# A change to a kernel

A Trainium2 kernel in raw Bass. Each change is traced through the code before it is run; then its result is given, and at the end why.

## The inputs

From the reference program:

~~~python
kernel_name = 'mk_decoder_preln_d1_seqx_r8_9f3df1'
~~~

The reference program's inputs, by name, type and shape:

~~~text
x: float32 [16, 64, 512]
ctx_4096: float32 [16, 64, 512]
L0_attn_Wq: float32 [4096, 512]
L0_attn_bq: float32 [4096]
L0_attn_Wk: float32 [1024, 512]
L0_attn_bk: float32 [1024]
L0_attn_Wv: float32 [1024, 512]
L0_attn_bv: float32 [1024]
L0_attn_Wo: float32 [512, 4096]
L0_attn_M: float32 [8, 128, 128]
L0_attn_z: float32 [8, 128]
L0_xattn_Wq: float32 [512, 4096]
L0_xattn_Wk: float32 [512, 512]
L0_xattn_Wv: float32 [512, 512]
L0_xattn_Wo: float32 [4096, 512]
L0_ffn_router_weight: float32 [64, 512]
L0_ffn_router_bias: float32 [64]
L0_ffn_expert_bias: float32 [64, 512]
~~~

## The kernel

This version passes the check below. Parts that the changes do not touch are left out, as marked.

~~~python
import concourse.bass as bass
from concourse import mybir
from contextlib import ExitStack
def decoder_layer(
    nc: bass.Bass,
    x_in: bass.AP,
    ctx_in: bass.AP,
    attn_Wq: bass.AP,
    attn_bq: bass.AP,
    attn_Wo: bass.AP,
    attn_M: bass.AP,
    attn_z: bass.AP,
# ... lines 13 to 20 left out
):
# ... lines 22 to 25 left out
    AX = mybir.AxisListType.X
    P = 128
    B, S, D = x_in.shape
    NT = B * S // P
# ... lines 30 to 32 left out
    H = attn_Wq.shape[0] // P
    MH = attn_M.shape[0]
    GREP = H // MH
    KV = x_Wk.shape[1] // P
    GH = H // KV
    NE = router_w.shape[0]
# ... lines 39 to 41 left out
    assert (NT, KC, H, MH, KV, GH, NE) == (8, 4, 32, 8, 4, 8, 64)
# ... lines 43 to 53 left out
    keys_dram = nc.dram_tensor("keys_dram", (KV, 2, P, NTOK), F, kind="Internal").ap()
    vals_dram = nc.dram_tensor("vals_dram", (2, NTOK, KV * P), F, kind="Internal").ap()
    q_dram = nc.dram_tensor("q_dram", (KV, NT, P, GH // 2, 2 * P), F, kind="Internal").ap()
    ctx = ExitStack()
    with ctx:
# ... lines 59 to 105 left out
        oT = sb("oT", [P, 2, GH, P], R)
        k_ring = sb("k_ring", [P, 4, 2, P])
        v_ring = sb("v_ring", [P, 2, 2, 2, P], R)
        m1 = sb("m1", [P, HALF])
# ... lines 110 to 112 left out
        bank = [ctx.enter_context(nc.psum_tensor(f"bank{i}", [P, 512], F)) for i in range(8)]
# ... lines 114 to 116 left out
        wo = regA[:, :, :].rearrange("p a (h n) -> p a h n", h=GH)
# ... lines 118 to 121 left out
        q_ring = qbuf[:, 2048:4096].rearrange("p (r j b h s) -> p r j b h s", r=2, j=GH // 2, b=2, h=2)
# ... lines 123 to 150 left out
        wo_raw = raw16[:, :].rearrange("p (h n) -> p h n", h=GH)
# ... lines 152 to 177 left out
        top = wq_flat[:, 15 * NE:16 * NE].rearrange("p (r w n) -> p r w n", r=2, w=4)
        last_meanvar, last_vareps, last_rstd = top[:, 1, 1, 4:6], top[:, 1, 1, 6:7], top[:, 1, 1, 7:8]
# ... lines 180 to 193 left out
        tr_used = sem("tr_used")
        mm_done = sem("mm_done")
        mm_act = sem("mm_act")
# ... lines 197 to 226 left out
        t_lo = sem("t_lo")
        wo_hi = sem("wo_hi")
        wo_lo = sem("wo_lo")
# ... lines 230 to 232 left out
        q_done = sem("q_done")
        q_copied = sem("q_copied")
        q_summed = sem("q_summed")
# ... lines 236 to 261 left out
        e_max_ready = sem("e_max_ready")
# ... lines 263 to 281 left out
        tr_order += [(kind, m) for m in range(EARLY, MH) for kind in ("mem", "wo")]
        tr_order += [("latent", t) for t in range(NT)]
# ... lines 284 to 290 left out
        mm_order += [("vlat", t) for t in range(NT)]
        def tr(kind, i):
            return tr_order.index((kind, i))
        def mm(kind, i):
            return mm_order.index((kind, i))
        def mm_act_count(k):
            return sum(kind != "query" for kind, _ in mm_order[:k + 1])
        def mm_dve_count(k):
            return sum(kind in ("query", "memwo") for kind, _ in mm_order[:k + 1])
        def tr_bank(k):
            kind, i = tr_order[k]
            if kind in ("mem", "wo"):
                return bank[(5, 6)[kind == "wo"]] if i < EARLY else bank[kind == "wo"]
            if kind in ("ctx", "latent"):
                return bank[i % 2]
            return bank[(kind, i) == ("x", 0) or (kind == "wqa" and i < NT - 1)]
        def mm_bank(k):
# ... lines 308 to 313 stand in the diff
        FOLD_BUFFER = (2, 0, 1, 2, 0, 1, 0, 1)
        def fold_raw(m):
            r = FOLD_BUFFER[m]
            return woa_third if r == 2 else woa_raw[:, r, :, :, :]
        def x_rows(t):
            if t == 2:
# ... lines 320 to 335 left out
        KPAIRS = KV // 2
        PAIRS = KPAIRS + KV * GH // 2
        LEAD = KPAIRS + 4
        def pair_of(g, t):
            return 4 * g + LEAD + (t + 1) // 2
# ... lines 341 to 344 left out
        def follows(p, n):
            return not isinstance(p, int) or p >= n
        def kv_count(slot, n):
            return 16 * len([j for j in range(n) if j % 3 == slot])
# ... lines 349 to 352 left out
        def _(sp):
# ... lines 354 to 380 left out
            for m in range(1, MH):
                if m < 3:
                    sp.wait_ge(tr_done, tr("ctx", 4 * m - 1) + 1)
# ... lines 384 to 386 left out
            sp.wait_ge(tr_done, tr("mem", EARLY - 1) + 1)
            sp.dma_start(mem[:, :, :], mem_heads[:, MH // 2:MH, :]).then_inc(mem_loaded, 16)
            sp.wait_ge(tr_done, tr("wo", MH - 1) + 1)
            load_wkv(0, 1)
            sp.dma_start(wo_raw, wo_rows[:, 0:GH, :]).then_inc(wo_loaded, 16)
            def load_pair(p):
                sp.wait_ge(form_lo, 4 * p if follows(p, 3) else 4)
                sp.dma_start(wq_raw[:, :, :], wq_rows[:, :, bass.ds((p - KPAIRS) * (2 * P), 2 * P)])\
                  .then_inc(wq_loaded, 16)
            def store_keys(p):
                for f in range(2):
                    sp.wait_ge(q_summed, 7 * p + (4, 7)[f])
                    sp.dma_start(keys_dram[2 * p:2 * p + 2, 1, :, f * HALF:(f + 1) * HALF].rearrange("h d n -> d h n"),
                                 k_stage[:, f, :, :]).then_inc(q_stored[f], 16)
            def store_pair(g, j, p):
                for f in range(2):
                    sp.wait_ge(q_summed, 7 * p + (4, 7)[f])
# ... lines 404 to 422 left out
            for p in range(LEAD):
# ... lines 424 to 437 left out
            sp.wait_ge(q_stored[0], 16 * LEAD)
            def step(g, t, last, first_step=False):
# ... lines 440 to 454 left out
                if t == 1 and not last:
                    sp.wait_ge(wo_lo, 8 * g + 8)
                    sp.dma_start(wo_raw, wo_rows[:, bass.ds(8 * g + 8, GH), :]).then_inc(wo_loaded, 16)
                if first_step:
                    load_pair(LEAD + 2)
                if has_pair(g, t):
                    p = pair_of(g, t)
                    if t % 2 == 0:
                        store_pair(g + (LEAD - KPAIRS + t // 2) // 4, (t // 2) % 4, p)
                    elif has_pair(g, t + 4):
# ... lines 465 to 482 left out
            for t in range(1, NT):
                step(KV - 1, t, True)
                if t >= 4:
                    store(t - 4)
                if t == 1:
                    sp.wait_ge(wo_lo, KV * GH)
# ... lines 489 to 499 left out
        def _(pool):
# ... lines 501 to 513 left out
            for m in range(MH):
# ... lines 515 to 519 left out
                if 2 <= m < MH - 2:
                    pool.wait_ge(tr_done, tr("wo", m - 2) + 1)
# ... lines 522 to 544 left out
            def scale_expert(e):
                if e >= 2:
                    pool.wait_ge(out_written[e % 2], 16 * (e // 2))
                pool.wait_ge(e_sum_ready, e + 1)
                nc.gpsimd.tensor_tensor(e_out_of(e), e_xn_of(e), top[:, e % 2, 2, 2:3].broadcast_to([P, D]),
                                        ALU.mult).then_inc(e_weighted, 1)
                pool.wait_ge(e_weighted, e + 1)
# ... lines 552 to 558 stand in the diff
                    .then_inc(wo_lo, 1)
            for t in range(1, NT):
                if t >= 3:
                    scale_expert(t - 3)
                if t >= 2:
                    root(NT + t)
                if t < NT - 1:
                    v_low(KV - 1, t + 1)
# ... lines 567 to 570 left out
        def _(pe):
            pe.wait_ge(consts_set, 3)
            def tr_free(k):
                last = max([j for j in range(k) if tr_bank(j) is tr_bank(k)], default=None)
                if last is not None:
                    pe.wait_ge(tr_used, last + 1)
            def mm_free(k):
                last = max([j for j in range(k) if mm_bank(j) is mm_bank(k)], default=None)
                if last is not None:
                    pe.wait_ge(mm_act, mm_act_count(last))
# ... lines 581 to 588 left out
            def product(k, left, right):
# ... lines 590 to 594 left out
                last.then_inc(mm_done, 1)
            def context_transposes(i, tiles=None):
                pe.wait_ge(ctx_loaded[i], 16)
                for t in tiles or (2 * i, 2 * i + 1):
                    transpose_rows(tr("ctx", t), ctx_raw[:, t, :])
# ... lines 600 to 602 left out
                        lambda b, c: srcT(b, c, half * HALF, HALF))
            def values(k, wkv, srcT, t):
                product(k, lambda a, c: srcT(a, c, t * P, P),
                        lambda b, c: wkv(b, 0)[:, c, :])
            def spin(count):
                for i in range(count):
# ... lines 609 to 620 stand in the diff
                for i, (a, b) in enumerate(PARTS):
                    if i == early:
                        pe.wait_ge(wkv_lo, c + 1)
                    if i == 2 * early:
                        pe.wait_ge(tr_used, tr("ctx", t) + 1)
                    last = nc.tensor.matmul(mm_bank(mm("vctx", t))[:, :], ctxT[:, a, c, t * P:(t + 1) * P],
                                            wkv1(b, 0)[:, c, :], start=c == 0 and i == 0,
                                            stop=c == KC - 1 and i == 2)
                if c == KC - 1:
                    last.then_inc(mm_done, 1)
            for t in range(2, NT):
                pe.wait_ge(tr_used, tr("ctx", t) + 1)
                values(mm("vctx", t), wkv1, ctx_cols, t)
                if t < 4:
                    context_transposes(t)
            def memory_wq(m):
                if m % 2 == 0:
                    pe.wait_ge(wqa_loaded[m // 2], 16)
                transpose_rows(tr("wqa", m), wqa_raw[:, m, :])
            def x_transposes(t):
                pe.wait_ge(xn_ready, t + 1)
                transpose_rows(tr("x", t), x_rows(t))
            def memory_transposes(m):
                k = tr("mem", m)
# ... lines 645 to 648 left out
            def wo_transposes(m):
                k = tr("wo", m)
# ... lines 651 to 656 left out
            def memory_weights(m):
                k = mm("memwo", m)
                mm_free(k)
                pe.wait_ge(tr_used, tr("wo", m) + 1)
# ... lines 661 to 663 left out
                last.then_inc(mm_done, 1)
            x_transposes(0)
            pe.wait_ge(wkv_lo, 2 * KC)
            for i in range(NT):
# ... lines 668 to 678 left out
                keys(mm("kctx", i), wkv1, ctx_cols, i // KV, i % KV)
            def memory_query(i):
                tile, quad = divmod(i, 2)
                pe.wait_ge(tr_used, tr("wqa", MH - 1 if i else 3) + 1)
                product(mm("query", i),
# ... lines 684 to 712 left out
            def memory_output(s):
                t, quad = divmod(s, 2)
                pe.wait_ge(sig_lo, s + 1)
                if s < 2:
                    pe.wait_ge(mm_dve, mm_dve_count(mm("memwo", (EARLY, MH)[s] - 1)))
# ... lines 718 to 727 left out
            def latent_transposes(t):
                pe.wait_ge(xn_ready, NT + t + 1)
                transpose_rows(tr("latent", t), xn[:, t % 2, :])
            for i in range(2 * NT + 4):
                memory_step(i)
            pe.wait_ge(wkv_lo, 3 * KC)
            for t in range(4):
                values(mm("vlat", t), wkv2, xn_cols, t)
                if t in (0, 2):
# ... lines 737 to 742 stand in the diff
                    last = nc.tensor.matmul(k_bank[:, :], forms[:, p[1], a, i, c, :], right(b)[:, c, :],
                                            start=j == 0, stop=j == 5)
                last.then_inc(q_done, 1)
            X, Y, Z = bank[2], bank[3], bank[6]
            def product_1(p):
                pe.wait_ge(form_lo, 4 * p[0] + 1)
                if follows(p[0], 1):
                    pe.wait_ge(q_summed, 7 * p[0] - 4)
                pair_product(p, X, A11, lambda b: x_block(0, 0, b))
            def product_6(p):
                pe.wait_ge(form_lo, 4 * p[0] + 4)
                if follows(p[0], 1):
                    pe.wait_ge(q_summed, 7 * p[0] - 1)
                pair_product(p, Y, S2, lambda b: t_block(T2, b))
            def product_2(p):
                if follows(p[0], 1):
                    pe.wait_ge(q_summed, 7 * p[0])
                pair_product(p, Z, A12, lambda b: x_block(1, 0, b))
            def product_7(p):
# ... lines 762 to 770 stand in the diff
                pair_product(p, Z, S4, lambda b: x_block(1, 1, b))
            pe.wait_ge(mm_act, mm_act_count(mm("vlat", 6)))
            for p in range(LEAD + 1):
# ... lines 774 to 780 stand in the diff
                if p == LEAD:
                    break
                product_2(pair)
                if p == 0:
                    pe.wait_ge(t_lo, 2)
                product_7(pair)
# ... lines 787 to 793 left out
            def project(g, t, release, heads=range(GH)):
# ... lines 795 to 798 left out
                for h in heads:
                    if t == 0:
                        pe.wait_ge(wo_lo, 8 * g + h + 1)
                    for i, (a, b) in enumerate(PARTS):
                        last = nc.tensor.matmul(bank[7][:, :], oT[:, a, h, :], wo[:, b, h, :],
                                                start=h == 0 and i == 0, stop=h == GH - 1 and i == 2)
                    if release and h < GH - 1:
                        last.then_inc(wo_used, 1)
                    if h == GH - 1:
# ... lines 808 to 818 left out
            def router_transposes():
                pe.wait_ge(expert_loaded, 64)
                pe.wait_ge(q_summed, 7 * PAIRS)
# ... lines 822 to 825 left out
            def last_transposes():
                e = NT - 1
                pe.wait_ge(e_xnT_ready, e)
                for half in range(2):
                    pe.wait_ge(proj_added, 8 * (KV - 1) + e + 2 + half)
# ... lines 831 to 835 left out
            def expert_transposes(e):
                if e == NT - 2:
                    pe.wait_ge(proj_added, 8 * (KV - 1) + e + 2)
# ... lines 839 to 883 left out
                    return
                for a in range(2):
                    last = nc.tensor.matmul(bank[2][:, :], e_wT[:, e % 2, :], e_both[:, a, :],
                                            start=a == 0, stop=a == 1)
                last.then_inc(mix_done, 1)
            def step(g, t, last_group, first_step=False):
# ... lines 890 to 895 stand in the diff
                    pe.wait_ge(q_loaded[t % 2], 16 * (4 * g + (t + 1) // 2))
                pe.wait_ge(k_loaded[t % 4], 16 * (2 * g + t // 4 + 1))
                for bb in range(2):
                    if not first_step:
                        pe.wait_ge(pT_lo, 2 * n - 1 + bb)
                    for p in range(4):
# ... lines 902 to 912 left out
                elif pair:
                    product_4(pair)
                divided = not pair and not (last_group and t >= 2)
                front = range(GH - 2) if divided else range(GH)
                if last_group and t == 2:
# ... lines 918 to 923 left out
                if last_group and t >= 2:
                    expert_transposes(t - 2)
                if last_group and t >= 3:
# ... lines 927 to 933 left out
                if last_group and t >= 2:
                    expert_logits(t - 2)
                if last_group and t >= 3:
# ... lines 937 to 940 left out
                elif pair:
                    product_5(pair)
                    product_3(pair)
                elif divided:
                    if t == 0:
                        project(g - 1, 7, True, range(GH - 2, GH))
                    else:
                        project(g, t - 1, False, range(GH - 2, GH))
# ... lines 949 to 967 left out
            for t in range(1, NT):
                step(KV - 1, t, True)
            expert_transposes(NT - 2)
            project_first(KV - 1, NT - 1)
            expert_logits(NT - 2)
            pe.wait_ge(oT_lo, 2 * KV * NT + 2)
            project(KV - 1, NT - 1, False, range(2, 5))
            expert_weights(NT - 3)
            project(KV - 1, NT - 1, False, range(5, GH))
            expert_mix(NT - 3)
            expert_weights(NT - 2)
# ... lines 979 to 984 stand in the diff
        def _(act):
            def high(dst, src):
                return nc.scalar.copy(dst, src)
            def raw_pair(p, head):
                return raw_weights(p)[:, :, head * P:(head + 1) * P]
            def form_dst(slot, a, i):
                return forms[:, slot, a, i:i + 2, :, :].rearrange("p i c n -> p (i c) n")
            def direct_high(p, slot):
                if follows(p, 2):
                    act.wait_ge(wq_loaded, 16 * p)
                    act.wait_ge(q_done, 7 * p - 7)
                high(form_dst(slot, 0, A11), raw_pair(p, 0)).then_inc(form_hi, 1)
            def scale_keys(p):
                if p == 0:
                    act.wait_ge(wq_loaded, 16)
                else:
# ... lines 1001 to 1013 stand in the diff
                    act.wait_ge(q_summed, 7 * p - 5)
                nc.scalar.copy(m1[:, :], bank[2][:, :]).then_inc(q_copied, 1)
            def keep_first(p):
                act.wait_ge(q_summed, 7 * p + 4)
                nc.scalar.copy(q_ring[:, 0, p - KPAIRS, :, :, :], q_stage[:, 0, 0:2, :, :]).then_inc(q_kept, 1)
            def v_high(g, t):
# ... lines 1020 to 1023 left out
            def tr_high(k, dst, src=None):
                act.wait_ge(tr_done, k + 1)
                high(dst, tr_bank(k)[:, :] if src is None else src).then_inc(tr_hi, 1)
# ... lines 1027 to 1035 left out
            def ctx_high(t):
                tr_high(tr("ctx", t), ctxT[:, 0, :, t * P:(t + 1) * P], blocks(tr("ctx", t)))
            def save_kv(k, n, dst, key=False):
                act.wait_ge(mm_done, k + 1)
                if n >= 3:
                    act.wait_ge(kv_written[n % 3], 16 * (n // 3))
                if key:
                    nc.scalar.mul(kv_slots[n % 3], mm_bank(k)[:, :], SCALE).then_inc(mm_act, 1)
                else:
                    nc.scalar.copy(kv_slots[n % 3], mm_bank(k)[:, :]).then_inc(mm_act, 1)
                act.wait_ge(mm_act, mm_act_count(k))
                act.dma_start(dst, kv_slots[n % 3]).then_inc(kv_written[n % 3], 16)
            def save_key(k, n, s, i):
                g, half = i % KV, i // KV
                save_kv(k, n, keys_dram[g, s, :, half * HALF:(half + 1) * HALF], True)
            def save_value(t):
                save_kv(mm("vctx", t), t, vals_dram[0, t * P:(t + 1) * P, :])
# ... lines 1053 to 1073 left out
            def memory_wq(m):
                tr_high(tr("wqa", m), wqaT(0, m // 4)[:, m % 4, :, :], blocks(tr("wqa", m)))
            def x_high(t):
                tr_high(tr("x", t), xn_tile(0, t), half_blocks(tr("x", t)))
            def memory_rows(m):
                tr_high(tr("mem", m), memT[:, 0, :], tr_bank(tr("mem", m))[:, 0:P])
                tr_high(tr("wo", m), wofT[:, 0, :], tr_bank(tr("wo", m))[:, :])
            def memory_weights(m):
                k = mm("memwo", m)
                act.wait_ge(mm_done, k + 1)
                high(memwo[:, 0, m, :], mm_bank(k)[:, :]).then_inc(mm_act, 1)
            x_high(0)
            for i in range(NT):
# ... lines 1087 to 1100 left out
                save_key(mm("kctx", i), NT + i, 0, i)
            def latent_high(t):
                tr_high(tr("latent", t), xn_tile(0, t), half_blocks(tr("latent", t)))
            def memory_step(i):
# ... lines 1105 to 1108 left out
                if i < 2 * NT:
                    act.wait_ge(mm_dve, mm_dve_count(mm("query", i)))
# ... lines 1111 to 1138 left out
                if output_in(i) and i < 2 * NT:
                    latent_high(output_in(i) - 1)
                if i == 2 * NT + 2:
                    latent_high(output_in(i - 1) - 1)
            def save_latent_values(t):
                save_kv(mm("vlat", t), 16 + t, vals_dram[1, t * P:(t + 1) * P, :])
# ... lines 1145 to 1151 stand in the diff
                if t == 0:
                    act.wait_ge(wkv_lo, 3 * KC)
                    scale_keys(0)
                    direct_high(0, 0)
                if t == 2:
                    scale_keys(1)
                if t == 3:
                    summed_high(0, 0)
                    direct_high(1, 1)
# ... lines 1161 to 1174 stand in the diff
                    act.wait_ge(y_done, NT)
                    act.wait_ge(wo_loaded, 16)
                if KPAIRS <= p < LEAD:
                    for h in range(2 * (p - KPAIRS), 2 * (p - KPAIRS) + 2):
                        wo_high(0, h)
                if p == LEAD - 1:
                    v_high(0, 0)
                if KPAIRS <= p < LEAD:
                    keep_first(p)
                if p < LEAD:
# ... lines 1185 to 1191 left out
            def save_last_xn():
                e = NT - 1
                act.wait_ge(logits_done, e - 1)
                for half in range(2):
                    act.wait_ge(e_tr_done, e + half + 1)
                    nc.scalar.copy(e_xnT[:, e % 2, 2 * half:2 * half + 2, :],
                                   bank[6 - half][:, 0:2 * P].rearrange("p (k n) -> p k n", k=2))\
                        .then_inc(e_xnT_ready, 1)
            def scale_rows(e):
# ... lines 1201 to 1205 left out
                nc.scalar.activation(e_out_of(e), resid[:, e, :], ACT.Identity, bias=top[:, e % 2, 2, 4:5],
                                     scale=top[:, e % 2, 2, 3:4]).then_inc(e_scaled, 1)
# ... lines 1208 to 1216 left out
            def expert_exp(e):
                act.wait_ge(e_max_ready, e + 1)
                nc.scalar.activation(small[:, e % 2, 1, :], small[:, e % 2, 0, :], ACT.Exp,
                                     bias=top[:, e % 2, 1, 0:1], accum_out=top[:, e % 2, 2, 0:1])\
                    .then_inc(e_exp_done, 1)
            def step(g, t, last_group, first_step=False):
                n = 8 * g + t
                pair = pair_of(g, t) if has_pair(g, t) else None
                slot = (LEAD + (t + 1) // 2 + 1) % 2
# ... lines 1226 to 1234 left out
                if t % 2 and pair is not None:
                    copy_1(pair)
                if not (last_group and t == 7):
# ... lines 1238 to 1240 left out
                if first_step or t % 2 and has_pair(g, t + 2):
                    summed_high(pair + 1, slot)
                if t == 0 and not first_step:
                    act.wait_ge(wo_loaded, 16 * g + 16)
                    for h in range(4 if pair is not None else 2):
                        act.wait_ge(wo_used, (GH - 1) * (g - 1) + h + 1)
                        wo_high(g, h)
                if last_group and t == 2:
                    expert_high()
                if last_group and t >= 2:
                    save_expert_xn(t - 2)
                if last_group and t >= 3:
# ... lines 1253 to 1258 left out
                if t == 0 and not first_step and pair is None:
# ... lines 1260 to 1262 left out
                if last_group and t == NT - 1:
                    for part in range(2):
                        heads = slice(part * GH // 2, (part + 1) * GH // 2)
                        for bb in range(2):
# ... lines 1267 to 1269 left out
                            high(oT[:, 0, heads, bb * S:(bb + 1) * S],
                                 bank[4 + bb][:, :].rearrange("p (h s) -> p h s", h=GH)[:, heads, :])\
                                .then_inc(oT_hi, 1)
                else:
                    for bb in range(2):
                        act.wait_ge(pv_done, 2 * n + bb + 1)
                        high(oT[:, 0, :, bb * S:(bb + 1) * S],
                             bank[4 + bb][:, :].rearrange("p (h s) -> p h s", h=GH)).then_inc(oT_hi, 1)
                if t == 0 and not first_step:
                    if pair is not None:
                        act.wait_ge(proj_done, 8 * g)
                    for h in range(4 if pair is not None else 5, GH):
                        wo_high(g, h)
                if t % 2 == 0 and has_pair(g, t + 3):
                    direct_high(pair + 2, (slot + 1) % 2)
                if last_group and 2 <= t < NT - 1:
# ... lines 1286 to 1292 left out
                step(2, t, False)
            step(3, 0, False)
            for t in range(1, NT):
                step(KV - 1, t, True)
            save_expert_xn(NT - 2)
            expert_exp(NT - 3)
# ... lines 1299 to 1306 stand in the diff
        @block.vector
        def _(dve):
            steps = [0]
            def settled(ins):
                steps[0] += 1
                ins.then_inc(dve_step, 1)
                dve.wait_ge(dve_step, steps[0])
# ... lines 1314 to 1319 left out
            def tr_low(k, dst, src, high):
                dve.wait_ge(tr_hi, k + 1)
                low(dst, src, high).then_inc(tr_used, 1)
            def moments(src, meanvar=meanvar, vareps=vareps):
                settled(nc.vector.bn_stats(stats[:, :], src))
                settled(nc.vector.bn_aggr(meanvar[:, :], stats[:, :]))
                nc.vector.tensor_scalar(vareps[:, :], meanvar[:, 1:2], LN_EPS, None, ALU.add)\
                    .then_inc(var_ready, 1)
            def scaled(k, src, dst, done):
                dve.wait_ge(rstd_ready, k + 1)
                nc.vector.tensor_scalar(dst, src, meanvar[:, 0:1], rstd[:, 0:1],
                                        ALU.subtract, ALU.mult).then_inc(done, 1)
# ... lines 1332 to 1338 left out
            for t in range(NT):
# ... lines 1340 to 1342 left out
                tr_low(tr("ctx", t), ctxT[:, 1, :, cols], blocks(tr("ctx", t)), ctxT[:, 0, :, cols])
                if t < 2:
                    wkv_low(0, wkv1, 0, 0, ((1,), (2, 3))[t])
            def x_moments(r):
# ... lines 1347 to 1350 left out
                settled(last)
                for t in range(4 * r, 4 * r + 4):
                    last = nc.vector.bn_aggr(x_meanvar[:, t, :], x_stats[:, t, :])
                settled(last)
                nc.vector.tensor_scalar(x_vareps[:, 4 * r:4 * r + 4], x_meanvar[:, 4 * r:4 * r + 4, 1], LN_EPS, None,
                                        ALU.add).then_inc(var_ready, 1)
            def norm_x(t):
                dve.wait_ge(rstd_ready, t // 4 + 1)
                if t >= 6:
                    dve.wait_ge(tr_done, tr("x", t % 2) + 1)
                nc.vector.tensor_scalar(x_rows(t), resid[:, t, :], x_meanvar[:, t, 0:1], x_rstd[:, t:t + 1],
                                        ALU.subtract, ALU.mult).then_inc(xn_ready, 1)
# ... lines 1363 to 1366 left out
            def memory_wq(m):
                tr_low(tr("wqa", m), wqaT(1, m // 4)[:, m % 4, :, :], blocks(tr("wqa", m)),
                       wqaT(0, m // 4)[:, m % 4, :, :])
            def memory_rows(m):
                tr_low(tr("mem", m), memT[:, 1, :], tr_bank(tr("mem", m))[:, 0:P], memT[:, 0, :])
                tr_low(tr("wo", m), wofT[:, 1, :], tr_bank(tr("wo", m))[:, :], wofT[:, 0, :])
            def memory_weights(m):
                k = mm("memwo", m)
                dve.wait_ge(mm_act, mm_act_count(k))
# ... lines 1376 to 1379 left out
            for i in range(NT):
                if i == 0:
                    x_low(tr("x", 0), 0)
                if i + 1 < NT:
                    x_low(tr("x", i + 1), i + 1)
# ... lines 1385 to 1394 left out
            def memory_step(i):
                quad = i % 2
                if i < 2 * NT:
                    k = mm("query", i)
                    dve.wait_ge(mm_done, k + 1)
# ... lines 1400 to 1404 left out
                if 1 <= i <= 2 * NT:
# ... lines 1406 to 1412 left out
                    for j in range(4):
                        head = slice(j * P, (j + 1) * P)
                        last = nc.vector.scalar_tensor_tensor(out=kvout[:, head], in0=sig[:, s % 3, head],
                                                              scalar=1.0, in1=z_all[:, 4 * (s % 2) + j, :],
                                                              op0=ALU.mult, op1=ALU.mult,
# ... lines 1418 to 1420 left out
                    settled(nc.vector.tensor_scalar(r, r, DEN_EPS, None, ALU.add))
# ... lines 1422 to 1441 left out
            def add_memory(t):
# ... lines 1443 to 1446 left out
                if t >= 2:
                    dve.wait_ge(tr_done, tr("latent", t - 2) + 1)
# ... lines 1449 to 1451 left out
            for i in range(2 * NT + 4):
# ... lines 1453 to 1458 left out
                if output_in(i) and i < 2 * NT:
                    x_low(tr("latent", output_in(i) - 1), output_in(i) - 1)
                if i == 2 * NT + 2:
                    x_low(tr("latent", output_in(i - 1) - 1), output_in(i - 1) - 1)
                if output_in(i) is not None and i != 2 * NT - 1:
# ... lines 1464 to 1472 left out
            def t_low(r):
                dve.wait_ge(t_hi, r + 1)
                k = (T2, 3, T4, T1)[r]
                low(t_block(k, 1), sums[:, (1, 2, 3, 0)[r], :, :], t_block(k, 0)).then_inc(t_lo, 1)
            def form_dst(slot, a, i):
                return forms[:, slot, a, i:i + 2, :, :].rearrange("p i c n -> p (i c) n")
# ... lines 1479 to 1491 stand in the diff
                return q_stage[:, half, :, head, :] if follows(p, KPAIRS) else k_stage[:, half, head, :]
            def in_order(p, rows):
                return rows[:, :].rearrange("p (b s) -> p b s", b=8) if follows(p, KPAIRS) else rows[:, :]
            def sum_u2(p):
                dve.wait_ge(q_done, 7 * p + 2)
                dve.wait_ge(q_copied, p + 1)
                if follows(p, 1):
                    dve.wait_ge(q_summed, 7 * p)
                sum_into(u2[:, :], m1[:, :], bank[3][:, :])
# ... lines 1501 to 1506 stand in the diff
                if follows(p, KPAIRS + 1) and not follows(p, LEAD + 1):
                    dve.wait_ge(q_kept, p - KPAIRS)
# ... lines 1509 to 1515 stand in the diff
                dve.wait_ge(q_summed, 7 * p + 3)
                sum_into(staged(p, 0, 1), in_order(p, u3), in_order(p, bank[6]))
            def sum_22(p):
                dve.wait_ge(q_done, 7 * p + 6)
                if not follows(p, 1):
                    dve.wait_ge(t_lo, 3)
                if follows(p, 1):
# ... lines 1523 to 1526 left out
            def sum_12(p):
                dve.wait_ge(q_done, 7 * p + 7)
                dve.wait_ge(q_summed, 7 * p + 6)
# ... lines 1530 to 1533 left out
            def wo_low(g, h):
                dve.wait_ge(wo_hi, 8 * g + h + 1)
                low(wo[:, 1, h, :], wo_raw[:, h, :], wo[:, 0, h, :]).then_inc(wo_lo, 1)
            x_low(tr("latent", NT - 2), NT - 2)
            dve.wait_ge(tr_used, tr("latent", NT // 2 - 1) + 1)
# ... lines 1539 to 1541 left out
            x_low(tr("latent", NT - 1), NT - 1)
            dve.wait_ge(tr_used, len(tr_order))
            block_sum(1, 1, 1)
            block_sum(2, 0, 1)
            dve.wait_ge(t_summed, 4)
            block_difference(0, 2, 0)
            summed_low(0, 0)
            direct_low(1, 1)
            block_difference(2, 1, 2)
            dve.wait_ge(t_summed, 6)
            block_difference(1, 1, 0)
# ... lines 1553 to 1575 stand in the diff
                        wo_low(0, 2 * (p - KPAIRS))
                    sum_12(p)
                    if p >= KPAIRS:
                        wo_low(0, 2 * (p - KPAIRS) + 1)
                if p == LEAD - 1:
                    v_low(0, 0)
            nc.vector.tensor_copy(stats[:, 0:1], meanvar[:, 0:1]).then_inc(proj_added, 1)
# ... lines 1583 to 1586 left out
            def expert_moments(e):
                dve.wait_ge(proj_added, 8 * (KV - 1) + e + 2)
# ... lines 1589 to 1599 left out
            def expert_max(e):
                r = e % 2
                logits, rest = small[:, r, 0, :], small[:, r, 3, :]
# ... lines 1603 to 1605 left out
                if e < NT - 2:
                    nc.vector.tensor_tensor(logits, bank[3][:, 0:NE], rout_b, ALU.add).then_inc(logits_saved, 1)
                    dve.wait_ge(logits_saved, e + 1)
                else:
                    mean, root = moments_of(e)
                    nc.vector.scalar_tensor_tensor(out=small[:, r, 4, :], in0=rout_sums, scalar=mean[:, 0:1],
                                                   in1=bank[3][:, 0:NE], op0=ALU.mult, op1=ALU.add)\
                        .then_inc(logits_saved, 1)
                    dve.wait_ge(logits_saved, e + 1)
# ... lines 1615 to 1623 stand in the diff
                expd, chosen, rest = (small[:, r, i, :] for i in range(1, 4))
                rsum = top[:, r, 2, 1:2]
                dve.wait_ge(e_exp_done, e + 1)
                dve.wait_ge(e_rest_ready, e + 1)
                nc.vector.scalar_tensor_tensor(out=chosen, in0=rest, scalar=TAKEN, in1=expd,
                                               op0=ALU.is_equal, op1=ALU.mult, accum_out=top[:, r, 3, 0:1])
                settled(nc.vector.reciprocal(rsum, top[:, r, 2, 0:1]))
                if e >= 2:
                    dve.wait_ge(e_wT_done, e - 1)
                settled(nc.vector.tensor_scalar(e_split[:, r, 0:NE], chosen, rsum, None, ALU.mult))
                nc.vector.scalar_tensor_tensor(out=e_split[:, r, NE:2 * NE], in0=chosen, scalar=rsum,
                                               in1=e_split[:, r, 0:NE].bitcast(F),
                                               op0=ALU.mult, op1=ALU.subtract).then_inc(e_w_ready, 1)
                nc.vector.tensor_tensor(top[:, r, 2, 2:3], top[:, r, 3, 0:1], rsum, ALU.mult)\
                    .then_inc(e_sum_ready, 1)
            def raw_weights_of(e):
# ... lines 1640 to 1643 left out
                settled(nc.vector.scalar_tensor_tensor(out=chosen, in0=rest, scalar=TAKEN, in1=expd,
                                                       op0=ALU.is_equal, op1=ALU.mult, accum_out=top[:, r, 3, 0:1]))
                dve.wait_ge(e_wT_done, e - 1)
                settled(nc.vector.tensor_copy(e_split[:, r, 0:NE], chosen))
                low(e_split[:, r, NE:2 * NE], chosen, e_split[:, r, 0:NE]).then_inc(e_w_ready, 1)
            def row_factors(e):
                r = e % 2
                mean, root = moments_of(e)
                rsum, esum, factor, offset = (top[:, r, 2, i:i + 1] for i in range(1, 5))
                settled(nc.vector.reciprocal(rsum, top[:, r, 2, 0:1]))
                settled(nc.vector.tensor_scalar(esum, top[:, r, 3, 0:1], rsum, root[:, 0:1], ALU.mult, ALU.mult))
                nc.vector.tensor_scalar(factor, esum, 1.0, None, ALU.add)
                nc.vector.tensor_scalar(offset, esum, mean[:, 0:1], -1.0, ALU.mult, ALU.mult)\
# ... lines 1657 to 1662 left out
            def add_raw_mix(e):
                dve.wait_ge(e_scaled, e + 1)
                dve.wait_ge(mix_done, e + 1)
                nc.vector.scalar_tensor_tensor(out=e_out_of(e), in0=bank[2][:, :], scalar=top[:, e % 2, 2, 1:2],
                                               in1=e_out_of(e), op0=ALU.mult, op1=ALU.add).then_inc(e_out_ready, 1)
            def add_last_mix():
                dve.wait_ge(e_scaled, NT)
                for half in range(2):
                    dve.wait_ge(mix_done, NT + half)
                    rows = e_out_of(NT - 1)[:, half * (D // 2):(half + 1) * (D // 2)]
                    nc.vector.scalar_tensor_tensor(out=rows, in0=bank[half][:, 0:D // 2],
                                                   scalar=top[:, (NT - 1) % 2, 2, 1:2], in1=rows,
                                                   op0=ALU.mult, op1=ALU.add).then_inc(e_out_ready, 1)
            def add_projection(n, t):
                dve.wait_ge(proj_done, n)
                rows = resid[:, (t - 1) % NT, :]
                nc.vector.tensor_tensor(rows, rows, bank[7][:, :], ALU.add).then_inc(proj_added, 1)
            def step(g, t, last_group, first_step=False):
                n = 8 * g + t
                for bb in range(2):
# ... lines 1683 to 1688 stand in the diff
                    expert_moments(t - 2)
                    if t >= 4:
                        add_mix(t - 4)
                    expert_rows(t - 2)
                p = pair_of(g, t) if has_pair(g, t) else None
                slot = (LEAD + (t + 1) // 2 + 1) % 2
                if first_step:
                    sum_11(p)
                if t % 2 and has_pair(g, t + 2):
                    direct_low(p + 1, slot)
                for bb in range(2):
                    dve.wait_ge(exp_done, 2 * n + bb + 1)
                    nc.vector.reciprocal(rrow[:, bb, :], rowsum[:, bb, :]).then_inc(rrow_ready, 1)
                    dve.wait_ge(rrow_ready, 2 * n + bb + 1)
# ... lines 1703 to 1708 stand in the diff
                    if t % 2:
                        sum_u2(p)
                    else:
                        sum_21(p)
                if not last_group:
                    v_low(g, t + 1)
                if first_step or t % 2 and has_pair(g, t + 2):
                    summed_low(p + 1, slot)
                if t == 0 and p is not None and not first_step:
                    for h in range(2):
                        wo_low(g, h)
                if t == 0 and p is None:
                    for h in range(2):
                        wo_low(g, h)
                if p is not None and not first_step:
                    add_projection(n, t)
                for bb in range(2):
                    dve.wait_ge(pT_hi, 2 * n + bb + 1)
                    low(pT[:, bb, 1, :], bank[bb][:, :], pT[:, bb, 0, :]).then_inc(pT_lo, 1)
# ... lines 1728 to 1734 stand in the diff
                if last_group and t >= 2:
                    expert_max(t - 2)
                if p is not None:
                    if t % 2:
                        sum_11(p)
                        sum_u3(p)
# ... lines 1741 to 1744 left out
                for part in range(2 if last_group and t == NT - 1 else 1):
                    for bb in range(2):
                        dve.wait_ge(oT_hi, 2 * n + 2 * part + bb + 1)
                        heads = slice(part * GH // 2, (part + 1) * GH // 2) if last_group and t == NT - 1 else slice(0, GH)
                        cols = slice(bb * S, (bb + 1) * S)
                        low(oT[:, 1, heads, cols], bank[4 + bb][:, :].rearrange("p (h s) -> p h s", h=GH)[:, heads, :],
                            oT[:, 0, heads, cols]).then_inc(oT_lo, 1)
                if t == 0 and not first_step and p is not None:
                    for h in range(4, GH):
                        wo_low(g, h)
                if last_group and t == NT - 1:
                    expert_moments(t - 1)
                if last_group and t >= 2:
# ... lines 1758 to 1766 left out
            for t in range(1, NT):
                step(KV - 1, t, True)
# ... lines 1769 to 1772 left out
            dve.wait_ge(proj_done, KV * NT)
# ... lines 1774 to 1777 left out
            dve.wait_ge(proj_added, 8 * KV + 2)
# ... lines 1779 to 1788 left out
def kernel(**inputs):
# ... lines 1790 to 1795 left out
    for name in _INS:
        a = _np.ascontiguousarray(inputs[name])
        arrays[f"in_{name}"] = a
        args.append(nc.dram_tensor(f"in_{name}", a.shape, _mybir.dt.from_np(a.dtype), kind="ExternalInput").ap())
    shape = inputs["x"].shape
    args.append(nc.dram_tensor("out_x", shape, _mybir.dt.float32, kind="ExternalOutput").ap())
# ... lines 1802 to 1804 left out
~~~

## The check

Each version is built for the chip and then run in the instruction-level simulator with its race detector on. The run must end, and the outputs must be finite and agree with the reference within bounds. A version can fail by a data race, a semaphore race, a deadlock, NaN or inf, wrong values, a read of memory that it has not written, or a refusal by the build. The simulator fills memory that was never written with NaN and refuses most reads of bytes that still belong to an earlier tile.

## Change 1, to the kernel above

~~~diff
--- before.py
+++ after.py
@@ -308,6 +308,8 @@
             kind, i = mm_order[k]
             if kind == "memwo":
                 return bank[4] if i % 2 else bank[7]
+            if (kind, i) == ("vlat", NT - 1):
+                return bank[0]
             return bank[2 + i % 2]
         def sig_bank(i):
             return bank[5 + i % 2]
@@ -552,7 +554,7 @@
                 nc.gpsimd.tensor_tensor(e_out_of(e), e_out_of(e), resid[:, e, :], ALU.add).then_inc(e_scaled, 1)
             pool.wait_ge(form_lo, 4 * PAIRS)
             nc.gpsimd.memset(ones, -1.0).then_inc(ones_set, 1)
-            for h in range(4, GH):
+            for h in range(3, GH - 2):
                 pool.wait_ge(wo_hi, GH * (KV - 1) + h + 1)
                 pool.wait_ge(wo_lo, GH * (KV - 1) + h)
                 nc.gpsimd.tensor_tensor(wo[:, 1, h, :], wo_raw[:, h, :], wo[:, 0, h, :].bitcast(F), ALU.subtract)\
@@ -609,12 +611,12 @@
                     nc.tensor.transpose(bank[7][:, (i % 4) * P:(i % 4 + 1) * P], ident[:, :], ident[:, :])
             spin(11)
             context_transposes(0, (0,))
-            spin(3)
+            spin(1)
             context_transposes(4, (1,))
             for t, c in ((0, 0), (0, 1), (1, 0), (1, 1), (0, 2), (1, 2), (0, 3), (1, 3)):
-                if (t, c) == (0, 3):
+                if (t, c) == (1, 2):
                     context_transposes(1)
-                early = t == 0 and c < 2
+                early = c < 2
                 if early:
                     pe.wait_ge(tr_hi, tr("ctx", t) + 1)
                     pe.wait_ge(wkv_hi, c + 1)
@@ -737,6 +739,8 @@
                     latent_transposes(NT - 2 + t // 2)
             for t in range(4, NT):
                 pe.wait_ge(tr_used, tr("latent", t) + 1)
+                if t == NT - 1:
+                    pe.wait_ge(tr_used, tr("latent", NT - 2) + 1)
                 values(mm("vlat", t), wkv2, xn_cols, t)
             def pair_product(p, k_bank, i, right):
                 for j, (c, (a, b)) in enumerate((c, ab) for c in range(2) for ab in PARTS):
@@ -762,9 +766,11 @@
                 pe.wait_ge(q_copied, p[0] + 1)
                 pair_product(p, X, S3, lambda b: t_block(3, b))
             def product_4(p):
-                pe.wait_ge(q_summed, 7 * p[0] + 2)
+                pe.wait_ge(q_summed, 7 * p[0] + 2 if follows(p[0], 1) else 1)
                 pair_product(p, Z, A22, lambda b: t_block(T4, b))
             def product_5(p):
+                if not follows(p[0], 1):
+                    pe.wait_ge(q_summed, 2)
                 pair_product(p, Y, S1, lambda b: t_block(T1, b))
             def product_3(p):
                 pe.wait_ge(q_summed, 7 * p[0] + 4)
@@ -774,7 +780,6 @@
                 pair = (p, p % 2)
                 product_1(pair)
                 if p == 0:
-                    pe.wait_ge(mm_act, mm_act_count(mm("vlat", 7)))
                     pe.wait_ge(sig_lo, 2 * NT)
                     pe.wait_ge(t_lo, 1)
                 product_6(pair)
@@ -890,6 +895,7 @@
                 n = 8 * g + t
                 pair = (pair_of(g, t), (LEAD + (t + 1) // 2) % 2) if has_pair(g, t) else None
                 if first_step:
+                    pe.wait_ge(mm_act, mm_act_count(mm("vlat", NT - 1)))
                     pe.wait_ge(tr_used, tr("latent", NT - 1) + 1)
                     pe.wait_ge(q_kept, LEAD - KPAIRS)
                 else:
@@ -979,6 +985,7 @@
             last_transposes()
             expert_logits(NT - 1)
             expert_mix(NT - 2)
+            spin(12)
             expert_weights(NT - 1)
             expert_mix(NT - 1)
         @block.scalar
@@ -1001,13 +1008,17 @@
                     act.wait_ge(k_raw_loaded, 16)
                 nc.scalar.mul(raw_weights(p), raw_weights(p), SCALE).then_inc(k_scaled, 1)
                 act.wait_ge(k_scaled, p + 1)
-            def summed_high(p, slot):
+            def outer_high(p, slot):
                 act.wait_ge(form_summed, 4 * p + 1)
                 high(forms[:, slot, 0, S3, :, :], diff[:, :, :]).then_inc(form_hi, 1)
                 act.wait_ge(form_summed, 4 * p + 2)
                 high(form_dst(slot, 0, S1), raw_pair(p, 1)).then_inc(form_hi, 1)
+            def inner_high(p, slot):
                 act.wait_ge(form_summed, 4 * p + 4)
                 high(form_dst(slot, 0, S2), raw_pair(p, 0)).then_inc(form_hi, 1)
+            def summed_high(p, slot):
+                outer_high(p, slot)
+                inner_high(p, slot)
             def copy_1(p):
                 act.wait_ge(q_done, 7 * p + 1)
                 if follows(p, 1):
@@ -1145,7 +1156,7 @@
             def t_high(r):
                 act.wait_ge(t_summed, (7, 6, 8, 5)[r])
                 high(t_block((T2, 3, T4, T1)[r], 0), sums[:, (1, 2, 3, 0)[r], :, :]).then_inc(t_hi, 1)
-            for t in range(NT):
+            for t in range(NT - 1):
                 save_latent_values(t)
                 if t in (0, 2):
                     latent_high(NT - 2 + t // 2)
@@ -1161,14 +1172,16 @@
                 if t == 5:
                     t_high(0)
                 if t == 6:
-                    summed_high(1, 1)
+                    outer_high(1, 1)
+            act.wait_ge(mm_done, mm("vlat", NT - 1) + 1)
             t_high(1)
+            t_high(2)
+            save_latent_values(NT - 1)
             for p in range(LEAD + 1):
-                if p == 0:
-                    t_high(2)
                 copy_1(p)
                 if p == 0:
                     t_high(3)
+                    inner_high(1, 1)
                 if 0 < p < LEAD:
                     summed_high(p + 1, (p + 1) % 2)
                 if p == KPAIRS:
@@ -1299,8 +1312,8 @@
             save_expert_weights(NT - 3)
             expert_exp(NT - 2)
             save_expert_weights(NT - 2)
+            save_last_xn()
             scale_rows(NT - 2)
-            save_last_xn()
             expert_exp(NT - 1)
             save_expert_weights(NT - 1)
             scale_rows(NT - 1)
@@ -1479,13 +1492,17 @@
             def direct_low(p, slot):
                 dve.wait_ge(form_hi, 4 * p + 1)
                 low(form_dst(slot, 1, A11), raw_weights(p)[:, :, 0:P], form_dst(slot, 0, A11)).then_inc(form_lo, 1)
-            def summed_low(p, slot):
+            def outer_low(p, slot):
                 dve.wait_ge(form_hi, 4 * p + 2)
                 low(forms[:, slot, 1, S3, :, :], diff[:, :, :], forms[:, slot, 0, S3, :, :]).then_inc(form_lo, 1)
                 dve.wait_ge(form_hi, 4 * p + 3)
                 low(form_dst(slot, 1, S1), raw_weights(p)[:, :, P:2 * P], form_dst(slot, 0, S1)).then_inc(form_lo, 1)
+            def inner_low(p, slot):
                 dve.wait_ge(form_hi, 4 * p + 4)
                 low(form_dst(slot, 1, S2), raw_weights(p)[:, :, 0:P], form_dst(slot, 0, S2)).then_inc(form_lo, 1)
+            def summed_low(p, slot):
+                outer_low(p, slot)
+                inner_low(p, slot)
             def sum_into(dst, left, k_bank):
                 nc.vector.tensor_tensor(dst, left, k_bank, ALU.add).then_inc(q_summed, 1)
             def staged(p, half, head):
@@ -1501,6 +1518,7 @@
             def sum_11(p):
                 dve.wait_ge(q_done, 7 * p + 3)
                 if not follows(p, 1):
+                    dve.wait_ge(q_copied, 1)
                     dve.wait_ge(t_lo, 2)
                 if follows(p, 1):
                     dve.wait_ge(q_stored[0], 16 * p)
@@ -1509,7 +1527,7 @@
                 sum_into(staged(p, 0, 0), in_order(p, m1), in_order(p, bank[6]))
             def sum_u3(p):
                 dve.wait_ge(q_done, 7 * p + 4)
-                dve.wait_ge(q_summed, 7 * p + 1)
+                dve.wait_ge(q_summed, 7 * p + 2)
                 sum_into(u3[:, :], u2[:, :], bank[2][:, :])
             def sum_21(p):
                 dve.wait_ge(q_done, 7 * p + 5)
@@ -1553,23 +1571,25 @@
             dve.wait_ge(t_summed, 7)
             block_difference(3, 3, 1)
             t_low(0)
-            summed_low(1, 1)
+            outer_low(1, 1)
             t_low(1)
+            t_low(2)
             for p in range(LEAD + 1):
                 if p:
                     direct_low(p + 1, (p + 1) % 2)
+                if p == 0:
+                    sum_11(p)
                 sum_u2(p)
                 if p == 0:
-                    t_low(2)
-                if p < LEAD:
+                    t_low(3)
+                elif p < LEAD:
                     sum_11(p)
-                if p == 0:
-                    t_low(3)
                 if p < LEAD:
                     if p:
-                        summed_low(p + 1, (p + 1) % 2)
+                        outer_low(p + 1, (p + 1) % 2)
                     sum_u3(p)
                     sum_21(p)
+                    inner_low(p + 1, (p + 1) % 2)
                     sum_22(p)
                     sum_u4(p)
                     if p >= KPAIRS:
@@ -1615,9 +1635,14 @@
                     dve.wait_ge(rstd_ready, 2 + NT + e + 1)
                     settled(nc.vector.scalar_tensor_tensor(out=logits, in0=small[:, r, 4, :], scalar=root[:, 0:1],
                                                            in1=rout_b, op0=ALU.mult, op1=ALU.add))
-                settled(nc.vector.max(top[:, r, 0, :], logits))
-                nc.vector.tensor_scalar(top[:, r, 1, 0:1], top[:, r, 0, 0:1], -1.0, None, ALU.mult)\
-                    .then_inc(e_max_ready, 1)
+                if e == NT - 1:
+                    nc.vector.tensor_reduce(top[:, r, 1, 0:1], logits, axis=AX, op=ALU.max, negate=True)\
+                        .then_inc(e_max_ready, 1)
+                    settled(nc.vector.max(top[:, r, 0, :], logits))
+                else:
+                    settled(nc.vector.max(top[:, r, 0, :], logits))
+                    nc.vector.tensor_scalar(top[:, r, 1, 0:1], top[:, r, 0, 0:1], -1.0, None, ALU.mult)\
+                        .then_inc(e_max_ready, 1)
                 nc.vector.match_replace(rest, top[:, r, 0, :], logits, TAKEN).then_inc(e_rest_ready, 1)
             def expert_top(e):
                 r = e % 2
@@ -1683,6 +1708,9 @@
                     dve.wait_ge(scores_done, 2 * n + bb + 1)
                     nc.vector.tensor_reduce(negmax[:, bb, :], bank[bb][:, :].rearrange("p (c n) -> p c n", c=4),
                                             axis=AX, op=ALU.max, negate=True).then_inc(negmax_ready, 1)
+                if last_group and t == 1:
+                    dve.wait_ge(wo_lo, GH * (KV - 1) + GH - 2)
+                    wo_low(KV - 1, GH - 2)
                 if last_group and t == 2:
                     save_router()
                 if last_group and t >= 2:
@@ -1703,6 +1731,8 @@
                     nc.vector.tensor_tensor(probs[:, bb, :, :], probs[:, bb, :, :],
                                             rrow[:, bb, :].unsqueeze(2).broadcast_to([P, 4, P]),
                                             ALU.mult).then_inc(probs_ready, 1)
+                if last_group and t == 1:
+                    wo_low(KV - 1, GH - 1)
                 if first_step:
                     sum_u3(p)
                 if p is not None:
@@ -1728,7 +1758,7 @@
                 if p is None:
                     add_projection(n, t)
                 if t == 0 and not first_step:
-                    for h in range(2, 4):
+                    for h in range(2, 3 if p is None else 4):
                         wo_low(g, h)
                 if last_group and t == 2:
                     expert_low()
~~~

### Trace

1. Hunks in order.
 - `mm_bank`: vlat 7 moves from bank[3] to bank[0].
 - Pool: the `wo` low loop goes from h=4..7 to h=3..5.
 - PE start: `spin(3)` becomes `spin(1)`; `context_transposes(1)` moves before (1,2); `early` also holds for t=1.
 - PE vlat 7: an added `tr_used` wait.
 - `product_4`/`product_5`: different `q_summed` values for p=0.
 - The vlat 7 `mm_act` wait moves from before `product_6(0)` to the first step.
 - `spin(12)` near the end writes bank[7].
 - ACT: `summed_high` is split; t_high(1), t_high(2), save 7 and inner_high(1,1) are reordered; `save_last_xn` precedes `scale_rows(NT-2)`.
 - DVE: `summed_low` is split; sum_11(0) precedes sum_u2(0); `sum_u3` waits 7p+2; `expert_max(7)` uses a negated reduce; `wo_low` heads 6 and 7 of group 3 move to step (3,1), and head 3 leaves DVE.

2. Bank[0] for vlat 7: is an old reader still there? Latent 6 transposes into `bank[i % 2]` = bank[0]. The loop already waits `tr_used` for latent 7, and latent 6 has a lower index in `tr_order`; the added wait is weaker but explicit. ACT reads bank[0] in `save_latent_values(7)`. The products use X, Y, Z = banks 2, 3, 6. The next printed writer is the first step's scores, behind `pe.wait_ge(mm_act, mm_act_count(mm("vlat", NT - 1)))`. For bank[3], the last user is now vlat 5, and the wait on vlat 6 before the product loop covers it, since ACT saves in order. Bank[2]'s last user is vlat 6 itself. Closed.

3. ACT reorder: t_high(1) used to follow save 7, whose first wait was `mm_done` of vlat 7. Can the t blocks now overwrite xn that vlat 7 reads? The new `act.wait_ge(mm_done, mm("vlat", NT - 1) + 1)` stands before t_high(1), so that order remains. t_high(2) waits `t_summed` 8, produced by `block_difference(3, 3, 1)` before DVE's t_low(0), which itself needs only t_high(0) from t=5. There is no cycle. `mm_act` increments keep their order.

4. DVE at p=0: t_low(0), outer_low(1,1), t_low(1), t_low(2), sum_11(0), sum_u2(0), t_low(3). `t_hi` runs 1, 2, 3 before copy_1(0), then 4, matching. t_low(2) no longer waits behind q_done 2; could it write what product_1 or product_6 reads? Its partner t_high(2) already wrote the same block's high part with no wait on those products, and T4 is a separate block from T2 and x_block(0,0). The layout line is left out; nothing printed shows an overlap.

5. `q_summed` at p=0 now means 1 = sum_11, 2 = sum_u2. sum_11 reads m1 behind the added `q_copied` 1 and bank[6] behind q_done 3. product_4 overwrites Z (bank[6]) after `q_summed` 1: sum_11 is done. product_5 overwrites Y (bank[3]) after 2: sum_u2 is done. sum_u3 reads u2 and now waits 7p+2: 2 at p=0, and at p=1 it waits 9 = sum_11, after u2 = 8. copy_1(1) waits 7·1−5 = 2, both readers of m1. product_1(1) waits 3 = u3. For p=LEAD=6 the first step issues sum_11 then sum_u3, giving 44 before the wait for 44. In ordinary odd steps sum_u2, sum_11 and sum_u3 keep that order. The counts agree.

6. Split forms: can the new positions deadlock? At p=0 DVE issues sum_u3, sum_21, then inner_low(1,1), which waits `form_hi` 8. ACT's inner_high(1,1) comes after t_high(3) and waits `form_summed` 8; outer_low(1,1) has already raised `form_lo` to 7. At p=1, outer_low(2) and inner_low(2) straddle sum_u3/sum_21; ACT runs summed_high(2) right after copy_1(1) and does not need those sums. At p=5, inner_low(6) ends at 28; at p=6 direct_low(7) gives 29. `form_lo` order is unchanged, so PE's and SP's counts hold. Pool's lines making `form_summed` are left out.

7. Early context work: with early=True, i=1 waits `wkv_lo`, i=2 waits `tr_used`; for t=1, i=0 has `tr_hi` of ctx 1 and `wkv_hi` c+1. PARTS itself is left out, but the t=0 path uses the same three parts. context_transposes(1) reuses banks 0 and 1, needing `tr_used` 1 and 2; (1,1) has already waited 2. No matmul result is needed for those increments.

8. `wo` heads of group 3: pair_of(3,0) = 18 = PAIRS, so p is None. DVE does 0, 1, then `range(2, 3)`, to `wo_lo` 27. Pool h=3 waits 27, then 4 and 5, to 30. DVE at step (3,1) waits 24+6 = 30, does 6 and 7, to 32. All eight are produced once and every handoff is ordered. Does PE stall DVE before heads 6, 7? PE's front is `range(GH - 2)`, needing only up to 30; the rest comes later. wo_low(7) is before the transposes' `pT_lo` and before `add_projection(25)`, and needs only ACT's wo_high(3,7) from step (3,0). SP's wait for 32 follows its own step(3,1). Groups 1 and 2 have pairs at t=0 and keep heads 2, 3.

9. `spin(12)` writes bank[7]: can DVE still read the last projection? `last_transposes` has waited `proj_added` 24+7+2+1 = 34. Increments total 1 initial copy + 31 adds + 2, the DVE's own wait `8 * KV + 2` agreeing. PE therefore follows all those reads. The Trainium skill's PSUM page makes one bank and quadrant the unit of conflict; the final mix reads banks 0 and 1 instead.

10. `save_last_xn` earlier: it waits e_tr_done, hence last_transposes, hence `proj_added` 34. Could DVE need scale_rows(6) first? add_raw_mix(6) waits `mix_done` 7, from expert_mix(6), which PE issues after last_transposes; so the final adds cannot stand behind it. No cycle.

11. expert_max(7): logits are settled in the else branch. The reduce reads [P, 64] and writes top[:, 1, 1, 0:1], clear of last_meanvar at 4:6. The Vector max into top[:, 1, 0, :] is settled before match_replace. The value equals the negated first maximum, and the same `tensor_reduce(... negate=True)` form serves negmax on the same engine.

12. Weighing: no fault was met. The riskiest new access is the vlat 7 write to bank[0] with its reader delayed past product_6; the first-step `mm_act` wait closes it. Next is the q_summed renumbering, closed by the branches in product_4 and product_5. The remaining doubt is aliasing of t blocks in left-out lines. The forecast is a pass.

Verdict before the run: it passes the check (chance of passing: 88 in 100).

### Result

The version passed the check. It also gave the right result on a Trainium2 chip.

## Why change 1 passed

A near version failed with a data race:

~~~text
RaceCondition: Single-core race (core 0)
READ(m1) without proper synchronization with prior op WRITE(m1) which is Activation instruction #245, but this READ is only synchronized with Activation instructions through #242.
Prior Instruction I-5136 : ACT TensorCopy wait:S[q_done]>=1 out=[dt.float32@m1_set:[[512, 128], [1, 512]]] in=[dt.float32@bank2_set:[[512, 128], [1, 512]]]  update:S[q_copied]++1
Current Instruction I-6811 : DVE TensorTensor wait:S[t_lo]>=2 out=[dt.float32@qbuf_set+2048:[[4096, 128], [1, 512]]] in=[dt.float32@m1_set:[[512, 128], [1, 512]], dt.float32@bank6_set:[[512, 128], [1, 512]]] op=AluOpType.add  update:S[q_summed]++1
~~~

From that version to this one:

~~~diff
--- before.py
+++ after.py
@@ -1519,4 +1519,5 @@
                 dve.wait_ge(q_done, 7 * p + 3)
                 if not follows(p, 1):
+                    dve.wait_ge(q_copied, 1)
                     dve.wait_ge(t_lo, 2)
                 if follows(p, 1):
~~~

The weakest place is the first pair. The change issues `sum_11(0)` before `sum_u2(0)` on the DVE. `sum_11` reads `m1`, which ACT's `copy_1(0)` writes. The old order needed no explicit wait there, because `sum_u2` carries `dve.wait_ge(q_copied, p + 1)` and ran first on the same engine.

`sum_11`'s other waits do not replace it. `q_done` 3 means PE finished `product_1`, `product_6` and `product_2`; the first PE product that waits on `q_copied` is `product_7`, the fourth. `t_lo` 2, and even `t_low(2)` just before, reach back only to `t_high` calls, which ACT issues before `copy_1(0)`. The added `dve.wait_ge(q_copied, 1)` orders the read after the copy.

The near version lacks only that line. Its message names I-5136, the ACT copy into `m1` that increments `q_copied`, and I-6811, the DVE add reading `m1` and `bank6`, synchronized only through Activation #242 while the copy is #245. #242 is likely `t_high(2)`.

The deciding rule comes from the code and the message, and a skill page agrees: engines run in parallel and synchronize only through semaphores. For later pairs `sum_u2` still precedes `sum_11`. The near version's effect on a chip is not run.

The trace in hindsight. The forecast was right. Step 5 decided it: "sum_11 reads m1 behind the added `q_copied` 1", with the recounts `q_summed` 1 and 2 for the first pair, 2 for `copy_1(1)` and 44 at p = 6. Step 12 ranked the vlat 7 bank above the `m1` order that the near version broke, but step 5 had already closed the latter. Step 4 rested on the left-out layout of the t blocks, step 6 on Pool's left-out `form_summed` lines, and step 7 on the left-out definition of PARTS. The simulator pass shows no fault from these in that run; the separate chip run gave the right result.

To carry over. When a reader is moved ahead of another reader on the same engine, check whether the later one held the only wait on the shared buffer's writer, and whether the moved reader's other semaphores really reach that write.
